# A change to a kernel

A Trainium2 kernel in raw Bass. Each change is traced through the code before it is run; then its result is given, and at the end why.

## The inputs

From the reference program:

~~~python
kernel_name = 'mk_adaln_d2_jaxref_r8_3477c4'
~~~

The reference program's inputs, by name, type and shape:

~~~text
L0_attn_x: float32 [8, 512, 128]
L0_attn_Wq: float32 [128, 128]
L0_attn_bq: float32 [128]
L0_attn_Wk: float32 [128, 128]
L0_attn_bk: float32 [128]
L0_attn_Wv: float32 [128, 128]
L0_attn_bv: float32 [128]
L0_attn_Wo: float32 [128, 128]
L0_attn_bo: float32 [128]
L0_attn_conv_w: float32 [8, 1, 3]
L0_attn_conv_b: float32 [8]
L0_ffn_g1: float32 [128]
L0_ffn_be1: float32 [128]
L0_ffn_mix_w: float32 [128, 128]
L0_ffn_mix_b: float32 [128]
L0_ffn_g2: float32 [128]
L0_ffn_be2: float32 [128]
L0_ffn_router_w: float32 [128, 8]
L0_ffn_w1: float32 [8, 128, 512]
L0_ffn_b1: float32 [8, 512]
L0_ffn_w2: float32 [8, 512, 128]
L0_ffn_b2: float32 [8, 128]
L0_c: float32 [8, 128]
L0_wmod: float32 [128, 768]
L1_attn_in_proj_w: float32 [512, 128]
L1_attn_conv_w: float32 [256, 1, 4]
L1_attn_conv_b: float32 [256]
L1_attn_x_proj_w: float32 [288, 256]
L1_attn_dt_proj_w: float32 [256, 256]
L1_attn_dt_proj_b: float32 [256]
L1_attn_A_log: float32 [256, 16]
L1_attn_D: float32 [256]
L1_attn_out_proj_w: float32 [128, 256]
L1_ffn_router_w: float32 [128, 8]
L1_ffn_router_b: float32 [8]
L1_ffn_w_c_fc: float32 [8, 128, 512]
L1_ffn_b_c_fc: float32 [8, 1, 512]
L1_ffn_w_gate: float32 [8, 128, 512]
L1_ffn_b_gate: float32 [8, 1, 512]
L1_ffn_w_c_proj: float32 [8, 512, 128]
L1_ffn_b_c_proj: float32 [8, 1, 128]
L1_c: float32 [8, 128]
L1_wmod: float32 [128, 768]
~~~

## The kernel

This version passes the check below. Parts that the changes do not touch are left out, as marked.

~~~python
from contextlib import ExitStack
import numpy as np
# ... lines 3 to 9 stand in the diff
P = 128
NT = S // P
HEADS, HD = 8, 16
TOPK = int(S * 0.2)
SCALE = 0.25 * 1.25
W_LO, W_HI = 25.0, 31.0
E, F = 8, 512
FC = F // P
# ... lines 18 to 23 stand in the diff
K_PART = (0, 1, 2, 0, 1, 2, 0, 1)
LOG1P = (0.99999999, -0.49999893, 0.3332971, -0.24951616, 0.19663274, -0.15269667, 0.10543624, -0.05637361,
         0.01954253, -0.00317606)
TILES = NT * HEADS
# ... lines 28 to 35 left out
FULL = (TOPK + 7) // 8
class Signal:
    def __init__(self, sem, per=1, unit=1):
        self.sem, self.per, self.unit, self.n = sem, per, unit, 0
    def up(self, ins):
        ins.then_inc(self.sem, self.unit)
        self.n += 1
        return ins
    def at(self, b, i=0):
        assert b * self.per + i >= 0
        return self.sem, (b * self.per + i + 1) * self.unit
    def all(self, b):
        return self.at(b, self.per - 1)
# ... lines 49 to 51 left out
    def up(self, ins):
        ins.then_inc(self.sem, 1)
        self.n += 1
        return self.n
    def settle(self):
        self.eng.wait_ge(self.sem, self.n)
# ... lines 58 to 60 left out
def emit(nc, ctx, A, out):
    sb = lambda name, shape, dt=F32: ctx.enter_context(nc.sbuf_tensor(name, shape, dt))
    ps = lambda name, shape, dt=F32: ctx.enter_context(nc.psum_tensor(name, shape, dt))
    pe, act, dve, pool, sp = nc.tensor, nc.scalar, nc.vector, nc.gpsimd, nc.sync
    sem = lambda name: ctx.enter_context(nc.semaphore("s_" + name))
    sig = lambda name, per=1, unit=1: Signal(sem(name), per, unit)
    od, oa = Own(dve, sem("dve")), Own(act, sem("act"))
    s_rare = sem("rare")
    ident = sb("ident", [P, P]); ones_block = sb("ones_block", [P, P])
    onehot = sb("onehot", [3 * 32, 32, P], BF16)
    stacker = sb("stacker", [E, 3 * 32])
    fold = sb("fold", [P, 32])
    zero_bf = sb("zero_bf", [P, S], BF16)
    iota_rev = sb("iota_rev", [P, NT, E])
# ... lines 75 to 80 stand in the diff
             ("cT", [P, 2, B]), ("A_log", [P, DC, NS]))
    LATER = (("mix_w", [P, P]), ("g1", [P, 1]), ("be1", [P, 1]), ("g2", [P, 1]), ("be2", [P, 1]), ("mix_b", [P, 1]),
             ("router0", [P, E]), ("router1", [P, E]), ("router1_b", [P, E]), ("b1T", [P, E * FC]), ("bfcT", [P, E * FC]),
             ("bgT", [P, E * FC]), ("b2", [E, D]), ("bproj", [E, D]), ("in_projT", [P, 2 * DI]), ("m_cw", [P, DC, 4]),
             ("m_cb", [P, DC]), ("m_D", [P, DC]), ("x_projT", [P, DC, DI + 6 * NS]), ("dt_projT", [P, DC, DI]),
# ... lines 86 to 96 stand in the diff
    W1, W2 = WF, WP
    upw = [sig(f"upw{s}", 12, 16) for s in range(2)]
    downw = [sig(f"downw{s}", 8, 16) for s in range(2)]
    def up_at(b, layer, e):
        return upw[e % 2].at(b, (e // 2, 4 + 2 * (e // 2) + 1)[layer])
    def down_at(b, layer, e):
        return downw[e % 2].at(b, 4 * layer + e // 2)
    def sp_up_weights(m):
        layer, e = m // E % 2, m % E
        if m >= 2 * E * B:
            return
        for t, name in (((W1, "w1"),), ((WF, "wfc"), (WG, "wgate")))[layer]:
            upw[e % 2].up(sp.dma_start(t[e % 2][:], A[name][e]))
    def sp_down_weights(m):
        layer, e = m // E % 2, m % E
        if m >= 2 * E * B:
            return
        downw[e % 2].up(sp.dma_start(WP[e % 2][:], A[("w2", "wproj")[layer]][e]))
# ... lines 115 to 126 left out
    att, rest = Space("att", 1), Space("rest", 5)
    in_tiles = lambda t: t[:].rearrange("p (a b) -> p a b", b=P)
    xr = [sb(f"xr{i}", [P, NT, D]) for i in range(3)]
# ... lines 130 to 132 left out
    QT = sb("QT", [P, S]); KT = sb("KT", [P, S])
# ... lines 134 to 160 left out
    below, masked, weighed, gathered = sig("below", TILES), sig("masked", TILES), sig("weighed", TILES), sig("gathered", TILES)
    summed, folded, keyed = sig("summed", GROUPS), sig("folded", GROUPS), sig("keyed", GROUPS)
    pooled, pool_ps, padded = sig("pooled"), sig("pool_ps"), sig("padded")
    scored, emph, expd = sig("scored", TILES), sig("emph", TILES), sig("expd", TILES)
    pturned, carried, mixed = sig("pturned", TILES), sig("carried", TILES), sig("mixed", TILES)
    shared, shareT, chosen, divided = sig("shared", NT), sig("shareT", NT), sig("chosen", NT), sig("divided", NT)
    proj_ps, projected, outT, attended = sig("proj_ps"), sig("projected"), sig("outT"), sig("attended")
# ... lines 168 to 206 stand in the diff
        loaded.up(sp.dma_start(wmod, A["wmod"].rearrange("l p n -> p l n")))
        xin.up(sp.dma_start(xr[0][:], A["x"][0].rearrange("(j p) d -> p j d", p=P)))
        for n, _ in LATER:
            late.up(sp.dma_start(wts[n][:], A[n]))
# ... lines 211 to 216 stand in the diff
                                    pattern=[[-1, P]], channel_multiplier=1))
        built.up(pool.memset(halfs[:], -0.5))
        built.up(pool.memset(ones_block[:], 1.0 / (S * W_LO))); pool.wait_ge(*built.at(0, 3))
        ob = ones_block[:].rearrange("p (g d) -> p g d", d=HD)
        built.up(pool.affine_select(out=ob, in_=ob, compare_op=ALU.is_ge, fill=0.0, base=0,
                                    pattern=[[-HD, HEADS], [0, HD]], channel_multiplier=1)); pool.wait_ge(*built.at(0, 4))
        built.up(pool.affine_select(out=ob, in_=ob, compare_op=ALU.is_ge, fill=0.0, base=HD - 1,
                                    pattern=[[HD, HEADS], [0, HD]], channel_multiplier=-1))
        built.up(pool.memset(zero_bf[:], 0.0))
        built.up(pool.memset(ones_col[:], 1.0))
        built.up(pool.memset(minus_big[:], 0.0)); pool.wait_ge(*built.at(0, 8))
        built.up(pool.affine_select(out=minus_big[:], in_=minus_big[:], compare_op=ALU.not_equal, fill=-BIG, base=0,
                                    pattern=[[-1, P]], channel_multiplier=1))
        built.up(pool.memset(fold[:], 0.0)); pool.wait_ge(*built.at(0, 10))
        ff = fold[:].rearrange("p (h d) -> p h d", d=HD)
        for a in range(3):
            built.up(pool.affine_select(out=ff, in_=ff, compare_op=ALU.not_equal, fill=1.0, base=-HD * a,
# ... lines 234 to 239 stand in the diff
        for a in range(3):
            hot.up(pool.affine_select(out=onehot[:], in_=onehot[:], compare_op=ALU.not_equal, fill=1.0, base=-32 * a,
                                      pattern=[[-1, 32], [0, P]], channel_multiplier=1)); pool.wait_ge(*hot.at(0, 2 + 2 * a))
            hot.up(pool.affine_select(out=stacker[:], in_=stacker[:], compare_op=ALU.not_equal, fill=1.0, base=32 * a,
                                      pattern=[[-1, 96]], channel_multiplier=1)); pool.wait_ge(*hot.at(0, 3 + 2 * a))
    def act_setup():
        act.wait_ge(*loaded.all(0))
        siluc.up(act.activation(wts["cT"][:], wts["cT"][:], ACT.Silu))
        siluc.up(act.activation(Aneg[:], wts["A_log"][:], ACT.Exp))
    def pe_setup():
        pe.wait_ge(*loaded.all(0))
        pe.wait_ge(*siluc.at(0, 0))
        for l in range(2):
            for j in range(6):
                mm = pe.matmul(att.bank[l][:, j * B:(j + 1) * B], wmod[:, l, j * P:(j + 1) * P], wts["cT"][:, l, :], start=True, stop=True)
            modp.up(mm)
        bop.up(pe.matmul(att.bank[3][:, 0:1], wts["Wo"][:], wts["bv"][:], start=True, stop=True))
    def dve_setup():
        for n in range(8 * FULL):
# ... lines 259 to 264 stand in the diff
        ready.up(dve.tensor_scalar(Aneg[:], Aneg[:], -1.0, None, ALU.mult))
        ready.up(dve.tensor_scalar(wts["bq"][:], wts["bq"][:], SCALE, None, ALU.mult))
        for l in range(2):
            dve.wait_ge(*modp.at(0, l))
            od.up(dve.tensor_copy(modT[l][:], att.bank[l][:, 0:6 * B].rearrange("p (j b) -> p b j", b=B))); od.settle()
            for j in (1, 4):
                od.up(dve.tensor_scalar(modT[l][:, :, j:j + 1], modT[l][:, :, j:j + 1], 1.0, None, ALU.add))
            od.settle()
            od.up(dve.tensor_scalar(sgn[:], modT[l][:], 0.0, 2.0, ALU.is_ge, ALU.mult)); od.settle()
            od.up(dve.tensor_scalar(sgn[:], sgn[:], 1.0, None, ALU.subtract)); od.settle()
            od.up(dve.tensor_tensor(stA[:], modT[l][:], sgn[:], ALU.mult)); od.settle()
            od.up(dve.tensor_scalar(stA[:], stA[:], 0.25, None, ALU.max)); od.settle()
            od.up(dve.tensor_tensor(modT[l][:, :, 2:3], stA[:, :, 2:3], sgn[:, :, 2:3], ALU.mult))
            ready.up(dve.tensor_tensor(modT[l][:, :, 5:6], stA[:, :, 5:6], sgn[:, :, 5:6], ALU.mult))
            od.settle()
# ... lines 280 to 285 stand in the diff
        eng.wait_ge(*ready.all(0))
        eng.wait_ge(*loaded.all(0))
    def pe_norm(w, b, k):
        yield 1.0
        yield 1.0
        for j in range(NT):
            pe.wait_ge(*w.normal.at(b, k * NT + j))
            mm = pe.transpose(in_tiles(w.bank[0])[:, j, :], w.nrm[:, j, :], ident[:])
# ... lines 294 to 297 left out
    def act_norm(w, b, k, scale, shift, dst):
        yield 1.0
        yield 1.0
        yield 1.0
        yield 1.0
        act.wait_ge(*w.turned.at(b, k))
        w.normed.up(act.activation(dst[:], w.bank[0][:], ACT.Identity, bias=shift, scale=scale))
        yield 2.0
# ... lines 306 to 335 left out
    def sp_stack(b, half):
        sp.wait_ge(*splitted.at(b, half))
        if b or half:
            sp.wait_ge(*stacked.at(b, 6 * half - 1))
# ... lines 340 to 343 left out
        sp.wait_ge(*bounced.at(b, 6 * half + 5))
        if half:
            sp.wait_ge(*below.all(b))
        elif b:
            sp.wait_ge(*scored.all(b - 1))
        for n, dst, order in ((0, ks, K_PART), (1, qs, Q_PART)):
# ... lines 350 to 356 left out
    def pe_prepare(b):
        bk = att.bank
# ... lines 359 to 362 left out
        for j in range(NT):
            mm = pe.matmul(bk[2][:, j * P:(j + 1) * P], att.hT[:, j * P:(j + 1) * P], wts["Wv"][:], start=True, stop=True)
# ... lines 365 to 368 left out
        for j in range(NT):
            mm = pe.transpose(in_tiles(bk[0])[:, j, :], in_tiles(att.c[1])[:, j, :], ident[:])
# ... lines 371 to 374 left out
        for j in range(NT):
            mm = pe.matmul(bk[3][:, 0:P], att.nrm[:, j, :], att.nrm[:, j, :], start=j == 0, stop=j == NT - 1)
        gram_ps.up(mm)
        pe.wait_ge(*qt.at(b))
        for j in range(NT):
            mm = pe.transpose(in_tiles(bk[0])[:, j, :], QT[:, j * P:(j + 1) * P], ident[:])
# ... lines 381 to 396 left out
        for _ in pe_refill(b, 0):
            yield 0.6
    def act_prepare(b):
        bk, mod = att.bank, modT[0][:, b]
# ... lines 401 to 424 left out
        for _ in act_refill(b, 0):
            yield 0.6
    def dve_prepare(b):
        bk, (c0, c1, c2) = att.bank, att.c
# ... lines 429 to 481 left out
        for _ in range(2 * GT):
# ... lines 483 to 485 left out
        for cost in (2.0, 1.0, 1.0, 2.0, 1.0, 1.0, 1.0, 1.0, 1.0, 2.0, 2.0, 1.0, 4.0, 9.0):
            yield cost
        for _ in range(2 * GT):
            yield 0.6
    def sp_prepare(b):
        for cost in (1.0, 1.0, 1.0, 1.0, 2.0, 2.0, 1.0, 1.0, 2.0, 1.0, 1.0, 1.0, 1.0, 1.0, 2.0, 2.0, 1.0):
            yield cost
        yield from sp_stack(b, 0)
        for _ in range(2 * GT):
# ... lines 495 to 535 left out
        for _ in between:
# ... lines 537 to 556 left out
        for _ in between:
# ... lines 558 to 648 left out
        for _ in between:
# ... lines 650 to 659 left out
        for _ in between:
# ... lines 661 to 706 left out
        sl, fl, few = slice(lo, hi), flagf[:, g], flag[:, g]
# ... lines 708 to 774 left out
        for _ in between:
# ... lines 776 to 781 left out
        for _ in between:
# ... lines 783 to 792 left out
        for _ in between:
# ... lines 794 to 799 left out
        for _ in between:
# ... lines 801 to 804 left out
        for cost in (1.0, 1.0, 1.0, 1.0, 4.0, 9.0):
# ... lines 806 to 810 left out
        for cost in (1.0, 1.0, 1.0, 4.0, 9.0):
# ... lines 812 to 833 left out
    def sp_rescale(b):
        if b + 1 < B:
            if b >= 2:
                sp.wait_ge(*sent.at(b - 2))
            xin.up(sp.dma_start(xr[(b + 1) % 3][:], A["x"][b + 1].rearrange("(j p) d -> p j d", p=P)))
        for _ in range(4):
# ... lines 840 to 928 left out
    def pe_project(b):
        bk = att.bank
        pe.wait_ge(*divided.all(b))
# ... lines 932 to 960 left out
    def pe_add(b, n):
        pe.wait_ge(*out0.at(b, n))
        turned_back.up(pe_turn(in_tiles(rest.c[0]), rest.bank[1]))
        yield 1.0
        yield 2.0
    def dve_add(b, n):
        yield 1.0
        dve.wait_ge(*turned_back.at(b, 2 + n))
        added.up(dve.tensor_tensor(xr[b % 3][:], xr[b % 3][:], in_tiles(rest.bank[1]), ALU.add))
        yield 2.0
    def idle_add():
        yield 1.0
        yield 2.0
    def dve_split_stacked(src, last):
        od.up(dve.tensor_copy(cpart[:], src)); od.settle()
        od.up(dve.tensor_tensor(cres[:], src, cpart[:], ALU.subtract)); od.settle()
        od.up(dve.tensor_copy(cmid[:], cres[:])); od.settle()
        od.up(dve.tensor_copy(cpart[32:64], cmid[32:64]))
        last.up(dve.tensor_tensor(cpart[64:96], cres[64:96], cmid[64:96], ALU.subtract))
    def pe_spread(e, bank):
        return pe.matmul(bank[:], onehot[:, e, :], cpart[:], start=True, stop=True)
    def pe_close(bank):
        return pe.matmul(bank[:], zero_bf[:, 0:P], zero_bf[:], start=False, stop=True)
    def bcast(v):
        return v[:].rearrange("p (j a) -> p j a", a=1).broadcast_to([P, NT, E])
    def dve_first_max(src, oh, vmax, scratch):
        od.up(dve.tensor_reduce(vmax[:], src[:], AX.X, ALU.max)); od.settle()
        od.up(dve.tensor_tensor(scratch[:], src[:], bcast(vmax), ALU.is_equal)); od.settle()
        od.up(dve.tensor_tensor(scratch[:], scratch[:], iota_rev[:], ALU.mult)); od.settle()
        od.up(dve.tensor_reduce(sv["m"][:], scratch[:], AX.X, ALU.max)); od.settle()
        od.up(dve.tensor_tensor(oh[:], scratch[:], bcast(sv["m"]), ALU.is_equal)); od.settle()
# ... lines 992 to 996 left out
    def pe_mixture0(b):
        bk, (c0, c1, c2) = rest.bank, rest.c
# ... lines 999 to 1013 left out
        for _ in range(5):
            yield 1.0
        pe.wait_ge(*chosenT.at(b))
# ... lines 1017 to 1020 left out
        pe.wait_ge(*ct_ready.at(b))
# ... lines 1022 to 1027 left out
        mod = modT[0][:, b]
# ... lines 1029 to 1039 left out
        for _ in range(5):
            yield 1.0
        yield 2.0
    def dve_mixture0(b):
        bk, (c0, c1, c2) = rest.bank, rest.c
# ... lines 1045 to 1047 left out
        dve.wait_ge(*turned_back.at(b, 0))
# ... lines 1049 to 1055 left out
        dve.wait_ge(*turned_back.at(b, 1))
# ... lines 1057 to 1069 left out
        od.up(dve.tensor_tensor(sm["lg"][:], sm["p"][:], sm["oh1"][:], ALU.subtract)); od.settle()
# ... lines 1071 to 1075 left out
        dve.wait_ge(*chosenT_ps.at(b))
        ct_ready.up(dve.tensor_copy(CT, bk[1][0:E]))
        yield 1.0
        dve.wait_ge(*stack_ps.at(b, 0))
# ... lines 1080 to 1085 left out
        for _ in range(3):
            yield 1.0
        yield from pool_norm(rest, b, 2)
        for _ in range(7):
            yield 1.0
        yield 2.0
    def pe_experts0(b):
        bk, n_all = rest.bank, E * FC
        pe.wait_ge(*stacks.at(b, 0))
        spread0.up(pe_spread(0, bk[2]))
        yield 1.0
        for n in range(n_all + 3):
            if n >= 3:
                e, c = (n - 3) // FC, (n - 3) % FC
                pe.wait_ge(*weighed0.at(b, n - 3))
                if c == 0:
                    pe.wait_ge(*down_at(b, 0, e))
# ... lines 1103 to 1118 left out
        bk, n_all = rest.bank, E * FC
# ... lines 1120 to 1138 left out
    def dve_experts0(b):
# ... lines 1140 to 1144 left out
        dve.wait_ge(*y0.at(b))
# ... lines 1146 to 1149 left out
        n_all = E * FC
# ... lines 1151 to 1163 left out
    def sp_experts0(b):
        yield 1.0
        for n in range(E * FC + 3):
            if n >= 3 and (n - 3) % FC == FC - 1:
                sp.wait_ge(*down0.at(b, n - 3))
                sp_down_weights(2 * E * b + (n - 3) // FC + 2)
            if n % FC == 0 and 0 < n:
                sp.wait_ge(*up0.at(b, n - 1))
# ... lines 1172 to 1175 left out
    def pe_mamba(b):
        bk = rest.bank
# ... lines 1178 to 1188 left out
        for m in range(DC):
            pe.wait_ge(*xed.at(b, DC - 1))
            if m == 0:
                pe.wait_ge(*split_in.all(b))
# ... lines 1193 to 1201 left out
        pe.wait_ge(*dins.all(b))
        for m in range(DC):
            for k in range(DC):
                mm = pe.matmul(bk[m][:], wts["dt_projT"][:, k, m * P:(m + 1) * P], din[k], start=k == 0, stop=k == DC - 1)
            dt_ps.up(mm)
            yield 1.0
        pe.wait_ge(*stacks.at(b, 1))
        pe.matmul(bk[2][:], zero_bf[:, 0:P], zero_bf[:], start=True, stop=False)
        for _ in range(3 + len(LOG1P) - 1):
# ... lines 1211 to 1213 left out
        bk = rest.bank
# ... lines 1215 to 1235 left out
        for _ in range(DC + 1):
# ... lines 1237 to 1239 left out
        softe.up(act.activation(e, e, ACT.Exp, scale=-1.0))
        for _ in range(2 + len(LOG1P) - 1):
            yield 1.0
        yield 2.0
    def dve_mamba(b):
        bk, c2 = rest.bank, rest.c[2]
        c = ((rest.c[0], rest.c[1]), (rest.c[2], cbs[0]))
        dve.wait_ge(*added.at(b, 0))
# ... lines 1248 to 1264 left out
        dve.wait_ge(*stack_ps.at(b, 1))
# ... lines 1266 to 1287 left out
        for _ in range(2 * DC + 2 * DC):
# ... lines 1289 to 1294 left out
        for _ in range(DC):
# ... lines 1296 to 1298 left out
        for _ in range(3 + len(LOG1P) - 1):
# ... lines 1300 to 1302 left out
    def pe_states(b):
        bk = rest.bank
# ... lines 1305 to 1326 left out
        for k in range(DC):
            yield 1.0
            pe.wait_ge(*yzd.at(b, k))
            mm = pe.matmul(bk[0][:], wts["out_projT"][:, k, :], yz[k], start=k == 0, stop=k == DC - 1)
# ... lines 1331 to 1335 left out
        bk = rest.bank
# ... lines 1337 to 1370 left out
    def dve_states(b):
        bk, (c0, c1, c2) = rest.bank, rest.c
# ... lines 1373 to 1393 left out
        for k in range(DC):
# ... lines 1395 to 1397 left out
            else:
                dve.wait_ge(*addedY.all(b))
# ... lines 1400 to 1405 left out
    def pool_states(b):
# ... lines 1407 to 1428 left out
        for _ in range(DC + 2):
            yield 1.0
        yield from idle_add()
    def pe_mixture1(b):
        bk = rest.bank
        yield from pe_norm(rest, b, 4)
        pe.wait_ge(*rest.normed.at(b, 4))
# ... lines 1436 to 1721 stand in the diff
            costs = [next(e, None) for e in engines]
            assert len(set(costs)) == 1, costs
            if costs[0] is None:
                return
            yield costs[0]
    def prepare(b):
        yield from lockstep(pe_prepare(b), act_prepare(b), dve_prepare(b), pool_prepare(b), sp_prepare(b))
    def attend(b):
# ... lines 1730 to 1732 left out
        yield from lockstep(pe_project(b), act_project(b), dve_project(b))
    def att_turn(b):
        yield from attend(b)
        if b + 1 < B:
            yield from prepare(b + 1)
    def the_rest(b):
        yield from lockstep(pe_mixture0(b), act_mixture0(b), dve_mixture0(b), pool_mixture0(b))
# ... lines 1740 to 1746 stand in the diff
        while first or second:
            if second is None or (first is not None and done_first / first_work <= done_second / second_work):
                cost = next(first, None)
                first, done_first = (first, done_first + cost) if cost is not None else (None, done_first)
            else:
                cost = next(second, None)
                second, done_second = (second, done_second + cost) if cost is not None else (None, done_second)
    ATT_WORK, REST_WORK = 265.0, 320.0
    sp_setup(); pool_setup(); act_setup(); pe_setup(); dve_setup()
    for eng in (pe, act, dve, pool, sp):
        started(eng)
    for _ in prepare(0):
        pass
    pool_one_hots()
# ... lines 1761 to 1766 stand in the diff
        together(att_turn(b + 1), ATT_WORK, the_rest(b), REST_WORK)
    for _ in the_rest(B - 1):
        pass
    sp.wait_ge(*sent.at(B - 1))
# ... lines 1771 to 1811 left out
~~~

## The check

Each version is built for the chip and then run in the instruction-level simulator with its race detector on. The run must end, and the outputs must be finite and agree with the reference within bounds. A version can fail by a data race, a semaphore race, a deadlock, NaN or inf, wrong values, a read of memory that it has not written, or a refusal by the build. The simulator fills memory that was never written with NaN and refuses most reads of bytes that still belong to an earlier tile. The race detector takes semaphore waits and drains, with what follows from them, as order. Queue order serves between TensorE's matmuls and transposes, except in the row-tile case below; on another engine it does not order a compute instruction's write after an earlier compute instruction's read, whatever the distance. It also counts as data races, when nothing orders them, two engines on one PSUM bank and 32-partition quadrant, reads included; two matmuls from different row tiles of one tiling mode into one bank and quadrant; and two Pool instructions in which different Q7 cores both read or both write the same 16 partitions, the cores being counted from each operand's start partition. A wait on an engine's compute instruction covers its earlier compute instructions. Most reads of SBUF or PSUM bytes last written under another tensor's name are refused, padding included.

## Change 1, to the kernel above

~~~diff
--- before.py
+++ after.py
@@ -3,7 +3,7 @@
 import concourse.bass as bass
 from concourse import mybir
 from concourse.alu_op_type import AluOpType as ALU
-F32, BF16, F16, I32 = mybir.dt.float32, mybir.dt.bfloat16, mybir.dt.float16, mybir.dt.int32
+F32, BF16, F16, I32, U32 = mybir.dt.float32, mybir.dt.bfloat16, mybir.dt.float16, mybir.dt.int32, mybir.dt.uint32
 ACT = mybir.ActivationFunctionType
 AX = mybir.AxisListType
 B, S, D = 8, 512, 128
@@ -18,6 +18,9 @@
 DI, NS = 256, 16
 DC = DI // P
 CAP = int(1.2 * 2 * S // E)
+SLOTS = E * CAP
+CHUNKS = (SLOTS + P - 1) // P
+PICKS = 2 * NT
 LN_EPS = 1e-5
 BIG = 1e30
 Q_PART = (0, 0, 0, 1, 1, 1, 2, 2)
@@ -75,6 +78,10 @@
     halfs = sb("halfs", [P, NT])
     minus_big = sb("minus_big", [P, P], BF16)
     ones_col = sb("ones_col", [P, 1])
+    upto = sb("upto", [P, P], BF16); ones_bf = sb("ones_bf", [P, P], BF16)
+    base = sb("base", [P, PICKS, E]); spare = sb("spare", [P, PICKS], U32)
+    slots = nc.dram_tensor("slots", (SLOTS + PICKS * P, D), F32, kind="Internal").ap()
+    results = nc.dram_tensor("results", (CHUNKS * P, D), F32, kind="Internal").ap()
     places = sb("places", [P, 8 * FULL])
     EARLY = (("Wq", [P, P]), ("Wk", [P, P]), ("Wv", [P, P]), ("WoA", [P, P]), ("WoB", [P, P]), ("Wo", [P, P]),
              ("bq", [P, 1]), ("bk", [P, 1]), ("bv", [P, 1]), ("bo", [P, 1]), ("attn_cb", [P, 1]), ("attn_cw", [P, 3]),
@@ -86,11 +93,13 @@
              ("dt_b", [P, DC]), ("out_projT", [P, DC, D]))
     wts = {n: sb("w_" + n, shape) for n, shape in EARLY + LATER}
     loaded, late = sig("loaded", len(EARLY) + 1, 16), sig("late", len(LATER), 16)
-    built, hot, cleared = sig("built", 14), sig("hot", 8), sig("cleared", 8 * FULL + E + 7)
+    built, hot, cleared = sig("built", 18), sig("hot", 8), sig("cleared", 8 * FULL + 2 * E + 7)
     siluc, modp, bop, ready = sig("siluc", 2), sig("modp", 2), sig("bop"), sig("ready", 5)
     modT = [sb(f"modT{l}", [P, B, 6]) for l in range(2)]
     stA = sb("stA", [P, B, 6]); sgn = sb("sgn", [P, B, 6])
     gbo = sb("gbo", [P, B]); bo2 = sb("bo2", [P, 1])
+    gbh = sb("gbh", [P, B]); gbb = sb("gbb", [P, B, E])
+    wiped, turnedP, gbs = sig("wiped", 5, 16), sig("turnedP"), sig("gbs", 2)
     Aneg = sb("Aneg", [P, DC, NS])
     WF = [sb(f"WF_{s}", [P, F]) for s in range(2)]; WG = [sb(f"WG_{s}", [P, F]) for s in range(2)]
     WP = [sb(f"WP_{s}", [P, FC, D]) for s in range(2)]
@@ -168,39 +177,45 @@
     sil2, gat2, hfc2, hg2 = (sb(n, [P, 2, S]) for n in ("sil", "gat", "hfc", "hg"))
     sil, gat, hfc, hg = ([t[:, u] for u in range(2)] for t in (sil2, gat2, hfc2, hg2))
     cbs = [sb(f"cbs{i}", [P, S]) for i in range(4)]
-    sm = {n: sb("sm_" + n, [P, NT, E]) for n in ("lg", "p", "t", "oh1", "oh2", "pw1", "pw2", "c")}
+    sm = {n: sb("sm_" + n, [P, NT, E]) for n in ("lg", "p", "t", "oh1", "oh2", "c")}
     sv = {n: sb("sv_" + n, [P, NT]) for n in ("m", "s", "r", "v1", "v2", "p1", "p2")}
-    CT, WT, OT = hfc[0][0:E], hg[0][0:E], rest.c[1][0:E]
+    CT = hfc[0][0:E]
     cols = sb("cols", [P, 4, DC, S])
-    rows4 = cols[0:E]
-    ohT, pwT, cum, tmpT = (rows4[:, n] for n in range(4))
-    one_row = sil2[0:E].rearrange("e u t -> e (u t)")
     cpart = sb("cpart", [3 * 32, S], BF16); cmid = sb("cmid", [3 * 32, S], BF16)
-    dpart = sb("dpart", [E, S], BF16); cres = sb("cres", [3 * 32, S])
-    junk = rest.c[0]
-    hst = [sb(f"hst{i}", [P, FC]) for i in range(2)]
-    yst = sb("yst", [P, E]); ystT = sb("ystT", [E, D])
+    cres = sb("cres", [3 * 32, S])
+    oh12 = sb("oh12", [P, PICKS, E], BF16)
+    at_f = sb("at_f", [P, PICKS, E]); beyond = sb("beyond", [P, PICKS], I32)
+    slot, goes = sb("slot", [P, PICKS], U32), sb("goes", [P, PICKS], U32)
+    flat = lambda t: t[:].rearrange("p u t -> p (u t)")
+    room = cols[:].rearrange("p n c t -> p (n c t)")
+    tokT, resT = room[:, 0:CHUNKS * P], room[:, 2 * CHUNKS * P:3 * CHUNKS * P]
+    rowsS = room[:, CHUNKS * P:2 * CHUNKS * P].rearrange("p (c d) -> p c d", d=D)
+    back = room[:, 0:PICKS * P].rearrange("p (m d) -> p m d", d=D)
+    wide = FC * CAP
+    prods = [flat(hg2)[:, 0:wide], flat(gat2)[:, 0:wide]]
+    acts = [flat(sil2)[:, 0:wide], flat(hfc2)[:, 0:wide]]
+    hid = [flat(hfc2)[:, wide + u * CAP:wide + (u + 1) * CAP] for u in range(2)]
     xpad = [sb(f"xpad{k}", [P, 3 + S]) for k in range(DC)]
     xi, sz, dl, dtx = (cols[:, n] for n in range(4))
     din, yz = hfc, hg
     bB, cB = cbs[0:2], cbs[2:4]
     dA, dBx, hs, hc = sil, gat + [rest.c[0][:], rest.c[1][:]], hfc, hg
-    turned_back, added = sig("turned_back", 5), sig("added", 3)
+    turned_back, added, out1 = sig("turned_back", 4), sig("added", 2), sig("out1", NT)
     mix_ps, mixd, lg_ps, expl, expld = sig("mix_ps"), sig("mixd"), sig("lg_ps", 2), sig("expl", 2), sig("expld", 2)
-    chosenT, chosenT_ps, ct_ready, stack_ps, stacks = sig("chosenT"), sig("chosenT_ps"), sig("ct_ready"), sig("stack_ps", 3), sig("stacks", 3)
+    chosenT, chosenT_ps, ct_ready, stack_ps, stacks = sig("chosenT"), sig("chosenT_ps"), sig("ct_ready"), sig("stack_ps", 2), sig("stacks", 2)
     spread0, cb0, up0, gated, weighed0, down0 = sig("spread0", E), sig("cb0", E), sig("up0", E * FC), sig("gated", E * FC), sig("weighed0", E * FC), sig("down0", E * FC)
-    y0, out0 = sig("y0"), sig("out0", 3)
+    y0, out0 = sig("y0"), sig("out0", 2)
     proj_in, split_in, conved, xed = sig("proj_in", 4), sig("split_in", 4), sig("conved", 2), sig("xed", 2)
     din_ps, dins, dt_ps, dts = sig("din_ps", 2), sig("dins", 2), sig("dt_ps", 2), sig("dts")
     soft, softe, stepped, y_open, zeroed = sig("soft"), sig("softe"), sig("stepped"), sig("y_open"), sig("zeroed")
     spreadB, spreadC, keptB, keptC = sig("spreadB", NS), sig("spreadC", NS), sig("keptB", NS), sig("keptC", NS)
     decays, inputs, scans, seen, summedY = sig("decays", 2 * NS), sig("inputs", 2 * NS), sig("scans", 2 * NS), sig("seen", 2 * NS), sig("summedY", NS)
     addedY, y_done, yzd, m_ps = sig("addedY", NS), sig("y_done"), sig("yzd", 2), sig("m_ps")
-    rows_ready, rowsT, rows_d, rows_a, wt_ready, ones_set = sig("rows_ready"), sig("rowsT"), sig("rows_d"), sig("rows_a"), sig("wt_ready"), sig("ones_set")
-    spreadW, keptW, spreadS, keptS = sig("spreadW", E), sig("keptW", E), sig("spreadS", E), sig("keptS", E)
-    up1, kept1, up2, joined, tanhs, doubled = (sig(n, E * FC) for n in ("up1", "kept1", "up2", "joined", "tanhs", "doubled"))
-    weighed1, starred, down1 = sig("weighed1", E * FC), sig("starred", E * FC), sig("down1", E * FC)
-    last_ps, lasts, lastT_ps, lastT, y1 = sig("last_ps", E), sig("lasts", E), sig("lastT_ps"), sig("lastT"), sig("y1")
+    picked1, counts1, routed, sent_in, slotted = sig("picked1"), sig("counts1"), sig("routed", 2), sig("sent_in", PICKS, 16), sig("slotted", 1, 16)
+    tok_ps, tok = sig("tok_ps", 3), sig("tok", 3)
+    up1, kept1, joined = (sig(n, E * FC) for n in ("up1", "kept1", "joined"))
+    tanhs, doubled, down1, resd = (sig(n, E) for n in ("tanhs", "doubled", "down1", "resd"))
+    res_ps, res_rows, stored, fetched = sig("res_ps", 3), sig("res_rows", 3), sig("stored", 1, 16), sig("fetched", PICKS, 16)
     def sp_setup():
         for n, _ in EARLY:
             loaded.up(sp.dma_start(wts[n][:], A[n]))
@@ -211,6 +226,10 @@
         for m in range(2):
             sp_up_weights(m)
             sp_down_weights(m)
+        sp.wait_ge(*built.at(0, 6))
+        for n in range(5):
+            wiped.up(sp.dma_start(slots[0:CHUNKS * P].rearrange("(p n r) d -> p n (r d)", p=P, n=5)[:, n],
+                                  zero_bf[:].bitcast(F32)))
     def pool_setup():
         built.up(pool.memset(ident[:], 0.0)); pool.wait_ge(*built.at(0, 0))
         built.up(pool.affine_select(out=ident[:], in_=ident[:], compare_op=ALU.not_equal, fill=1.0, base=0,
@@ -234,6 +253,11 @@
                                         pattern=[[-64, 2], [-1, HD]], channel_multiplier=1))
             if a < 2:
                 pool.wait_ge(*built.at(0, 11 + a))
+        built.up(pool.memset(ones_bf[:], 1.0))
+        built.up(pool.memset(upto[:], 1.0)); pool.wait_ge(*built.at(0, 15))
+        built.up(pool.affine_select(out=upto[:], in_=upto[:], compare_op=ALU.is_ge, fill=0.0, base=0,
+                                    pattern=[[1, P]], channel_multiplier=-1))
+        built.up(pool.iota(spare[:], pattern=[[P, PICKS]], base=SLOTS, channel_multiplier=1))
     def pool_one_hots():
         hot.up(pool.memset(onehot[:], 0.0)); pool.wait_ge(*hot.at(0, 0))
         hot.up(pool.memset(stacker[:], 0.0)); pool.wait_ge(*hot.at(0, 1))
@@ -259,6 +283,7 @@
             cleared.up(dve.memset(places[:, n:n + 1], float(n + 1)))
         for e in range(E):
             cleared.up(dve.memset(iota_rev[:, :, e:e + 1], float(E - e)))
+            cleared.up(dve.memset(base[:, :, e:e + 1], float(CAP * e - 1)))
         for tz in (Vp, Qpad, pool_pad, xpad[0], xpad[1], rexp, cmid):
             cleared.up(dve.memset(tz[:], 0.0))
         dve.wait_ge(*siluc.at(0, 1))
@@ -280,6 +305,13 @@
         dve.wait_ge(*bop.at(0))
         od.up(dve.tensor_tensor(bo2[:], att.bank[3][:, 0:1], wts["bo"][:], ALU.add)); od.settle()
         ready.up(dve.tensor_scalar(gbo[:], modT[0][:, :, 2], bo2[:], None, ALU.mult))
+    def pe_late():
+        turnedP.up(pe.transpose(rest.bank[0][:, 0:E], wts["bproj"][:], ident[0:E, 0:E]))
+    def dve_late():
+        gbs.up(dve.tensor_scalar(gbh[:], modT[1][:, :, 5], 0.5, None, ALU.mult))
+        dve.wait_ge(*turnedP.at(0))
+        gbs.up(dve.tensor_tensor(gbb[:], modT[1][:, :, 5:6].broadcast_to([P, B, E]),
+                                 rest.bank[0][:, 0:E].rearrange("p (a e) -> p a e", a=1).broadcast_to([P, B, E]), ALU.mult))
     def started(eng):
         eng.wait_ge(*built.all(0))
         eng.wait_ge(*cleared.all(0))
@@ -1436,286 +1468,213 @@
         lg_ps.up(pe_router("router1"))
         yield 1.0
         yield 2.5
+        pe.wait_ge(*picked1.at(b))
+        pe.matmul(bk[1][:, 0:PICKS * E], upto[:], oh12[:].rearrange("p m e -> p (m e)"), start=True, stop=False)
+        for m in range(PICKS - 1):
+            n = PICKS - 1 - m
+            mm = pe.matmul(bk[1][:, (m + 1) * E:PICKS * E], ones_bf[:], oh12[:, m:m + 1, :].broadcast_to([P, n, E]),
+                           start=False, stop=m == PICKS - 2)
+        counts1.up(mm)
+        yield 1.0
         yield 2.5
-        pe.wait_ge(*rows_ready.at(b))
-        for bank, name in zip(bk, ("oh1", "oh2", "pw1", "pw2")):
-            for j in range(NT):
-                mm = pe.transpose(in_tiles(bank)[0:E, j, :], sm[name][:, j, :], ident[:])
-        rowsT.up(mm)
-        for _ in range(5):
-            yield 2.5
-        pe.wait_ge(*wt_ready.at(b))
-        stack_ps.up(pe.matmul(bk[2][0:96, :], stacker[:], CT, start=True, stop=True))
-        yield 1.0
-        pe.matmul(bk[3][:], wts["bproj"][:], WT, start=True, stop=False)
+        yield 3.0
+        pe.wait_ge(*slotted.at(b))
+        for n, bank in enumerate((bk[0], bk[1], bk[3])):
+            for c in range(4 * n, min(4 * n + 4, CHUNKS)):
+                mm = pe.transpose(in_tiles(bank)[:, c % 4, :], rowsS[:, c, :], ident[:])
+            tok_ps.up(mm)
         yield 2.0
     def act_mixture1(b):
         bk = rest.bank
-        yield from act_norm(rest, b, 4, modT[1][:, b, 4:5], modT[1][:, b, 3:4], rest.hT)
+        mod = modT[1][:, b]
+        yield from act_norm(rest, b, 4, mod[:, 4:5], mod[:, 3:4], rest.hT)
         yield 1.0
         yield 2.5
         act.wait_ge(*expl.at(b, 1))
         expld.up(act.activation(sv["r"][:], sv["s"][:], ACT.Exp))
+        yield 1.0
         yield 2.5
-        yield 2.5
-        act.wait_ge(*rowsT.at(b))
-        for i in range(2):
-            a = act.activation(pwT[:, i, :], bk[2 + i][0:E], ACT.Copy)
-            (oa.up if i == 0 else rows_a.up)(a)
-        for _ in range(4):
-            yield 2.5
-        yield 1.0
+        yield 3.0
+        for n, bank in enumerate((bk[0], bk[1], bk[3])):
+            w = min(S, CHUNKS * P - n * S)
+            act.wait_ge(*tok_ps.at(b, n))
+            tok.up(act.activation(tokT[:, n * S:n * S + w], bank[:, 0:w], ACT.Identity, bias=mod[:, 3:4], scale=mod[:, 4:5]))
         yield 2.0
     def dve_mixture1(b):
         bk = rest.bank
+        oh1, oh2 = oh12[:, 0:NT], oh12[:, NT:PICKS]
         dve.wait_ge(*added.at(b, 1))
         yield from dve_norm(rest, b, 4, xr[b % 3])
         yield 1.0
         dve.wait_ge(*lg_ps.at(b, 1))
         od.up(dve.tensor_tensor(sm["lg"][:], logits, wts["router1_b"][:].rearrange("p (a e) -> p a e", a=1).broadcast_to([P, NT, E]), ALU.add)); od.settle()
-        dve_first_max(sm["lg"], sm["oh1"], sv["v1"], sm["t"])
-        od.up(dve.scalar_tensor_tensor(sm["p"][:], sm["oh1"][:], -BIG, sm["lg"][:], ALU.mult, ALU.add)); od.settle()
-        dve_first_max(sm["p"], sm["oh2"], sv["v2"], sm["t"])
+        dve_first_max(sm["lg"], oh1, sv["v1"], sm["t"])
+        od.up(dve.scalar_tensor_tensor(sm["p"][:], oh1, -BIG, sm["lg"][:], ALU.mult, ALU.add)); od.settle()
+        dve_first_max(sm["p"], oh2, sv["v2"], sm["t"])
+        picked1.up(dve.tensor_tensor(sm["oh1"][:], oh1, oh2, ALU.add))
         expl.up(dve.tensor_tensor(sv["s"][:], sv["v2"][:], sv["v1"][:], ALU.subtract))
         yield 2.5
-        yield 2.5
+        yield 1.0
+        dve.wait_ge(*counts1.at(b))
+        at = bk[1][:, 0:PICKS * E].rearrange("p (m e) -> p m e", e=E)
+        od.up(dve.scalar_tensor_tensor(at_f[:], at, float(CAP), oh12[:], ALU.is_gt, ALU.mult)); od.settle()
+        od.up(dve.tensor_reduce(beyond[:], at_f[:], AX.X, ALU.add)); od.settle()
+        od.up(dve.scalar_tensor_tensor(at_f[:], at, float(CAP), base[:], ALU.min, ALU.add)); od.settle()
+        od.up(dve.tensor_tensor(at_f[:], at_f[:], oh12[:], ALU.mult)); od.settle()
+        routed.up(dve.tensor_reduce(slot[:], at_f[:], AX.X, ALU.add))
+        dve.wait_ge(*routed.at(b, 0))
+        od.up(dve.tensor_copy(goes[:], slot[:])); od.settle()
+        routed.up(dve.copy_predicated(goes[:], beyond[:], spare[:]))
         dve.wait_ge(*expld.at(b, 1))
         od.up(dve.tensor_scalar(sv["s"][:], sv["r"][:], 1.0, None, ALU.add)); od.settle()
         od.up(dve.reciprocal(sv["p1"][:], sv["s"][:])); od.settle()
-        od.up(dve.tensor_tensor(sv["p2"][:], sv["p1"][:], sv["r"][:], ALU.mult)); od.settle()
-        od.up(dve.tensor_tensor(sm["pw1"][:], sm["oh1"][:], bcast(sv["p1"]), ALU.mult))
-        rows_ready.up(dve.tensor_tensor(sm["pw2"][:], sm["oh2"][:], bcast(sv["p2"]), ALU.mult))
+        od.up(dve.tensor_tensor(sv["p2"][:], sv["p1"][:], sv["r"][:], ALU.mult))
         yield 2.5
-        dve.wait_ge(*rowsT.at(b))
-        for i in range(2):
-            od.up(dve.tensor_copy(ohT[:, i, :], bk[i][0:E]))
-        od.up(dve.memset(one_row, 1.0)); od.settle()
-        yield 2.5
-        fl = lambda v: v.rearrange("e c t -> e (c t)")
-        dve.wait_ge(*rows_a.at(b))
-        od.up(dve.tensor_tensor_scan(fl(cum), one_row, fl(ohT), 0.0, ALU.mult, ALU.add)); od.settle()
-        for dst, test, what in ((CT, ALU.is_le, pwT), (OT, ALU.is_gt, pwT), (dpart, ALU.is_equal, ohT)):
-            od.up(dve.scalar_tensor_tensor(fl(tmpT), fl(cum), float(CAP), fl(what), test, ALU.mult)); od.settle()
-            od.up(dve.tensor_tensor(dst[:], tmpT[:, 0, :], tmpT[:, 1, :], ALU.add)); od.settle()
-            yield 2.5
-        wt_ready.up(dve.tensor_tensor(WT, pwT[:, 0, :], pwT[:, 1, :], ALU.add))
-        yield 1.0
-        dve.wait_ge(*stack_ps.at(b, 2))
-        dve_split_stacked(bk[2][0:96, :], stacks)
+        yield 3.0
         yield 2.0
     def pool_mixture1(b):
         yield from pool_norm(rest, b, 4)
         yield 1.0
-        for _ in range(7):
-            yield 2.5
-        yield 1.0
-        yield 2.0
-    def beside(n, aside):
-        if n >= 3:
-            next(aside, None)
-    def pe_aside(b, third):
-        for e in range(E):
-            if e + 1 < E:
-                yield from pe_weigh(b, e + 1, third)
-            else:
-                for _ in range(3):
-                    yield
-            for _ in range(3):
-                yield
-            pe.wait_ge(*starred.at(b, FC * e + FC - 1))
-            if e + 1 < E:
-                pe.wait_ge(*keptS.at(b, e + 1))
-            else:
-                pe.wait_ge(*lasts.at(b, e - 1))
-            for k in range(FC):
-                mm = pe.matmul(third[:, 0:1], WP[e % 2][:, k, :], hst[e % 2][:, k:k + 1], start=k == 0, stop=k == FC - 1)
-            last_ps.up(mm)
-            yield
-            yield
-    def pe_weigh(b, e, third):
-        if e == 1:
-            pe.wait_ge(*keptS.at(b, 0))
-        if e >= 2:
-            pe.wait_ge(*lasts.at(b, e - 2))
-        spreadW.up(pe_spread(e, third))
-        yield
-        yield
-        pe.wait_ge(*keptW.at(b, e))
-        spreadS.up(pe.matmul(third[:], onehot[0:E, e, :], dpart[:], start=True, stop=True))
-        yield
-    def act_weigh(b, e, third):
-        u = e % 2
-        yield
-        act.wait_ge(*spreadW.at(b, e))
-        if e >= 2:
-            act.wait_ge(*weighed1.at(b, FC * (e - 1) - 1))
-        keptW.up(act.activation(cbs[2 * u][:], third[:], ACT.Copy, scale=0.5))
-        yield
-        yield
-        act.wait_ge(*spreadS.at(b, e))
-        if e >= 2:
-            act.wait_ge(*starred.at(b, FC * (e - 1) - 1))
-        keptS.up(act.activation(cbs[2 * u + 1][:], third[:], ACT.Copy, scale=0.5))
-    def act_aside(b, third):
-        for e in range(E):
-            if e + 1 < E:
-                yield from act_weigh(b, e + 1, third)
-            else:
-                for _ in range(3):
-                    yield
-            for _ in range(5):
-                yield
-    def dve_aside(b, third):
-        for e in range(E):
-            for _ in range(7):
-                yield
-            dve.wait_ge(*last_ps.at(b, e))
-            lasts.up(dve.tensor_copy(yst[:, e:e + 1], third[:, 0:1]))
-            yield
+        yield 2.5
+        yield 1.0
+        yield 2.5
+        pool.wait_ge(*routed.at(b, 1))
+        if b == 0:
+            pool.wait_ge(*wiped.all(0))
+        for m in range(PICKS):
+            sent_in.up(pool.indirect_dma_start(slots, bass.IndirectOffsetOnAxis(ap=goes[:, m:m + 1], axis=0),
+                                               rest.nrm[:, m % NT, :], None))
+        yield 3.0
+        yield 2.0
+    def sp_mixture1(b):
+        for cost in (1.0, 1.0, 1.0, 1.0, 2.0, 1.0, 2.5, 1.0, 2.5):
+            yield cost
+        sp.wait_ge(*sent_in.all(b))
+        slotted.up(sp.dma_start(rowsS, slots[0:CHUNKS * P].rearrange("(c p) d -> p c d", p=P)))
+        yield 3.0
+        yield 2.0
+    STEPS1 = E * FC + 9
     def pe_experts1(b):
-        (hbank, gbank, third), total = rest.bank[0:3], rest.bank[3]
-        n_all = E * FC
-        pe.wait_ge(*stacks.at(b, 2))
-        for _ in pe_weigh(b, 0, third):
-            yield 1.0
-        aside = pe_aside(b, third)
-        for n in range(n_all + 4):
+        bk, n_all = rest.bank, E * FC
+        for n in range(STEPS1):
             e, c = n // FC, n % FC
             if n < n_all:
-                if n:
-                    pe.wait_ge(*kept1.at(b, n - 1))
+                if n == 0:
+                    pe.wait_ge(*tok.at(b, 2))
+                if n >= 2:
+                    pe.wait_ge(*joined.at(b, n - 2))
                 if c == 0:
                     pe.wait_ge(*up_at(b, 1, e))
-                up1.up(pe.matmul(hbank[:], WF[e % 2][:, c * P:(c + 1) * P], rest.hT[:], start=True, stop=True))
-            beside(n, aside)
+                x = tokT[:, e * CAP:(e + 1) * CAP]
+                pe.matmul(bk[n % 2][:, 0:CAP], WF[e % 2][:, c * P:(c + 1) * P], x, start=True, stop=True)
+                up1.up(pe.matmul(bk[n % 2][:, CAP:2 * CAP], WG[e % 2][:, c * P:(c + 1) * P], x, start=True, stop=True))
+            if n >= 7 and (n - 7) % FC == 0 and (n - 7) // FC < E:
+                e = (n - 7) // FC
+                pe.wait_ge(*doubled.at(b, e))
+                pe.wait_ge(*down_at(b, 1, e))
+                if e >= 3:
+                    pe.wait_ge(*resd.at(b, e - 3))
+                for k in range(FC):
+                    mm = pe.matmul(bk[3][:, (e % 3) * CAP:(e % 3 + 1) * CAP], WP[e % 2][:, k, :], acts[e % 2][:, k * CAP:(k + 1) * CAP],
+                                   start=k == 0, stop=k == FC - 1)
+                down1.up(mm)
             yield 1.3
-            if n < n_all:
-                if n:
-                    pe.wait_ge(*joined.at(b, n - 1))
-                up2.up(pe.matmul(gbank[:], WG[e % 2][:, c * P:(c + 1) * P], rest.hT[:], start=True, stop=True))
-            if n >= 3 and n - 3 < n_all:
-                m = n - 3
-                pe.wait_ge(*weighed1.at(b, m))
-                if m % FC == 0:
-                    pe.wait_ge(*down_at(b, 1, m // FC))
-                down1.up(pe.matmul(total[:], WP[m // FC % 2][:, m % FC, :], gat[m % 2], start=False, stop=False))
-            beside(n, aside)
-            yield 1.3
-        yield 2.0
-        pe.wait_ge(*lasts.all(b))
-        lastT_ps.up(pe.transpose(rest.bank[0][0:E, 0:P], yst[:], ident[:]))
-        yield 2.5
-        yield 2.5
-        pe.wait_ge(*lastT.at(b))
-        y1.up(pe.matmul(total[:], ystT[:], OT, start=False, stop=True))
-        yield 2.5
-        yield from pe_add(b, 2)
+        pe.wait_ge(*resd.all(b))
+        for n in range(3):
+            for c in range(4 * n, min(4 * n + 4, CHUNKS)):
+                w = min(P, SLOTS - c * P)
+                mm = pe.transpose(in_tiles(bk[n])[0:w, c % 4, :], resT[:, c * P:c * P + w], ident[:])
+            res_ps.up(mm)
+        yield 3.0
+        yield 5.0
+        yield 5.0
+        yield 2.0
     def act_experts1(b):
-        (hbank, gbank, third), total = rest.bank[0:3], rest.bank[3]
-        n_all = E * FC
-        for _ in act_weigh(b, 0, third):
-            yield 1.0
-        aside = act_aside(b, third)
-        for n in range(n_all + 4):
-            beside(n, aside)
-            yield 1.3
+        bk, n_all = rest.bank, E * FC
+        act.wait_ge(*gbs.all(0))
+        for n in range(STEPS1):
             if n < n_all:
                 act.wait_ge(*up1.at(b, n))
                 if n >= 2:
                     act.wait_ge(*joined.at(b, n - 2))
-                kept1.up(act.activation(hfc[n % 2], hbank[:], ACT.Identity, bias=wts["bfcT"][:, n:n + 1]))
-            if 0 <= n - 1 < n_all:
-                m = n - 1
-                act.wait_ge(*joined.at(b, m))
-                if m >= 2:
-                    act.wait_ge(*starred.at(b, m - 2))
-                    act.wait_ge(*weighed1.at(b, m - 2))
-                tanhs.up(act.activation(sil[m % 2], hg[m % 2], ACT.Tanh, scale=0.5))
-            beside(n, aside)
+                kept1.up(act.activation(hid[n % 2], bk[n % 2][:, 0:CAP], ACT.Identity, bias=wts["bfcT"][:, n:n + 1]))
+            if n >= 4 and (n - 4) % FC == 0 and (n - 4) // FC < E:
+                e = (n - 4) // FC
+                act.wait_ge(*joined.at(b, FC * e + FC - 1))
+                if e >= 2:
+                    act.wait_ge(*down1.at(b, e - 2))
+                tanhs.up(act.activation(acts[e % 2], prods[e % 2], ACT.Tanh, scale=0.5))
+            if n >= 8 and (n - 8) % FC == 0:
+                e = (n - 8) // FC
+                act.wait_ge(*down1.at(b, e))
+                resd.up(act.activation(resT[:, e * CAP:(e + 1) * CAP], bk[3][:, (e % 3) * CAP:(e % 3 + 1) * CAP], ACT.Identity,
+                                       bias=gbb[:, b, e:e + 1], scale=gbh[:, b:b + 1]))
             yield 1.3
-        yield 2.0
-        for _ in range(3):
-            yield 2.5
-        yield from idle_add()
+        for n in range(3):
+            w = min(4, CHUNKS - 4 * n)
+            act.wait_ge(*res_ps.at(b, n))
+            if n < 2:
+                res_rows.up(act.activation(rowsS[:, 4 * n:4 * n + 4, :], in_tiles(bk[n]), ACT.Copy))
+            else:
+                oa.up(act.activation(rowsS[:, 8, :], bk[n][:, 0:P], ACT.Copy))
+                res_rows.up(act.activation(rowsS[0:SLOTS - 9 * P, 9, :], bk[n][0:SLOTS - 9 * P, P:2 * P], ACT.Copy))
+        yield 3.0
+        yield 5.0
+        yield 5.0
+        yield 2.0
     def dve_experts1(b):
-        (hbank, gbank, third), total = rest.bank[0:3], rest.bank[3]
-        n_all = E * FC
-        for _ in range(3):
-            yield 1.0
-        aside = dve_aside(b, third)
-        for n in range(n_all + 4):
-            if 0 <= n - 1 < n_all:
-                m = n - 1
-                dve.wait_ge(*up2.at(b, m))
-                dve.wait_ge(*kept1.at(b, m))
-                if m >= 2:
-                    dve.wait_ge(*doubled.at(b, m - 2))
-                joined.up(dve.scalar_tensor_tensor(hg[m % 2], gbank[:], wts["bgT"][:, m:m + 1], hfc[m % 2], ALU.add, ALU.mult))
-            if 0 <= n - 2 < n_all:
-                m = n - 2
-                dve.wait_ge(*tanhs.at(b, m))
-                doubled.up(dve.scalar_tensor_tensor(sil[m % 2], sil[m % 2], 1.0, hg[m % 2], ALU.add, ALU.mult))
-            beside(n, aside)
+        bk, n_all = rest.bank, E * FC
+        for n in range(STEPS1):
+            if n < n_all:
+                e, c = n // FC, n % FC
+                dve.wait_ge(*kept1.at(b, n))
+                if c == 0 and e >= 2:
+                    dve.wait_ge(*doubled.at(b, e - 2))
+                joined.up(dve.scalar_tensor_tensor(prods[e % 2][:, c * CAP:(c + 1) * CAP], bk[n % 2][:, CAP:2 * CAP],
+                                                   wts["bgT"][:, n:n + 1], hid[n % 2], ALU.add, ALU.mult))
+            if n >= 5 and (n - 5) % FC == 0 and (n - 5) // FC < E:
+                e = (n - 5) // FC
+                dve.wait_ge(*tanhs.at(b, e))
+                doubled.up(dve.scalar_tensor_tensor(acts[e % 2], acts[e % 2], 1.0, prods[e % 2], ALU.add, ALU.mult))
             yield 1.3
-            if 0 <= n - 2 < n_all:
-                m = n - 2
-                e = m // FC
-                dve.wait_ge(*doubled.at(b, m))
-                dve.wait_ge(*keptS.at(b, e))
-                if e >= 2:
-                    dve.wait_ge(*last_ps.at(b, e - 2))
-                if m:
-                    dve.wait_ge(*starred.at(b, m - 1))
-                starred.up(dve.tensor_tensor_reduce(junk[:], sil[m % 2], cbs[2 * (e % 2) + 1][:], 1.0, 0.0, ALU.mult, ALU.add,
-                                                    hst[e % 2][:, m % FC:m % FC + 1]))
-            beside(n, aside)
+        yield 3.0
+        yield 5.0
+        yield 5.0
+        dve.wait_ge(*fetched.all(b))
+        x = xr[b % 3]
+        for i, p in enumerate(("p1", "p2")):
+            for j in range(NT):
+                done = (od if i == 0 else out1).up(dve.scalar_tensor_tensor(x[:, j, :], back[:, i * NT + j, :], sv[p][:, j:j + 1], x[:, j, :],
+                                                                             ALU.mult, ALU.add))
+            if i == 0:
+                od.settle()
+        yield 2.0
+    def pool_experts1(b):
+        for n in range(STEPS1):
             yield 1.3
-        yield 2.0
-        yield 2.5
-        dve.wait_ge(*lastT_ps.at(b))
-        lastT.up(dve.tensor_copy(ystT[:], rest.bank[0][0:E, 0:P]))
-        yield 2.5
-        yield 2.5
-        dve.wait_ge(*y1.at(b))
-        out0.up(dve.tensor_scalar(rest.c[0][:], total[:], modT[1][:, b, 5:6], None, ALU.mult))
-        yield from dve_add(b, 2)
-    def pool_experts1(b):
-        n_all = E * FC
-        for _ in range(3):
-            yield 1.0
-        for n in range(n_all + 4):
+        yield 3.0
+        yield 5.0
+        pool.wait_ge(*stored.at(b))
+        for m in range(PICKS):
+            fetched.up(pool.indirect_dma_start(back[:, m, :], None, results, bass.IndirectOffsetOnAxis(ap=slot[:, m:m + 1], axis=0)))
+        yield 5.0
+        yield 2.0
+    def sp_experts1(b):
+        for n in range(STEPS1):
+            if n % FC == 0 and 0 < n <= E * FC:
+                sp.wait_ge(*up1.at(b, n - 1))
+                sp_up_weights(2 * E * b + E + n // FC + 1)
+            if n >= 8 and (n - 8) % FC == 0:
+                sp.wait_ge(*down1.at(b, (n - 8) // FC))
+                sp_down_weights(2 * E * b + E + (n - 8) // FC + 2)
             yield 1.3
-            if 0 <= n - 2 < n_all:
-                m = n - 2
-                e = m // FC
-                pool.wait_ge(*doubled.at(b, m))
-                pool.wait_ge(*keptW.at(b, e))
-                if m >= 2:
-                    pool.wait_ge(*down1.at(b, m - 2))
-                weighed1.up(pool.tensor_tensor(gat[m % 2], sil[m % 2], cbs[2 * (e % 2)][:], ALU.mult))
-            yield 1.3
-        yield 2.0
-        for _ in range(3):
-            yield 2.5
-        yield from idle_add()
-    def sp_experts1(b):
-        for _ in range(3):
-            yield 1.0
-        for n in range(E * FC + 4):
-            if n % FC == 0 and 0 < n <= E * FC:
-                sp.wait_ge(*up2.at(b, n - 1))
-                sp_up_weights(2 * E * b + E + n // FC + 1)
-            yield 1.3
-            if n % FC == 3 and n > FC:
-                sp.wait_ge(*last_ps.at(b, n // FC - 1))
-                sp.wait_ge(*down1.at(b, n - FC))
-                sp_down_weights(2 * E * b + E + n // FC + 1)
-            yield 1.3
-        yield 2.0
-        for _ in range(3):
-            yield 2.5
-        yield from idle_add()
-        sp.wait_ge(*added.at(b, 2))
+        yield 3.0
+        sp.wait_ge(*res_rows.all(b))
+        stored.up(sp.dma_start(results.rearrange("(c p) d -> p c d", p=P), rowsS))
+        yield 5.0
+        yield 5.0
+        yield 2.0
+        sp.wait_ge(*out1.all(b))
         sent.up(sp.dma_start(out[b].rearrange("(j p) d -> p j d", p=P), xr[b % 3][:]))
     def lockstep(*engines):
         while True:
@@ -1740,7 +1699,7 @@
         yield from lockstep(pe_experts0(b), act_experts0(b), dve_experts0(b), pool_experts0(b), sp_experts0(b))
         yield from lockstep(pe_mamba(b), act_mamba(b), dve_mamba(b), pool_mamba(b))
         yield from lockstep(pe_states(b), act_states(b), dve_states(b), pool_states(b))
-        yield from lockstep(pe_mixture1(b), act_mixture1(b), dve_mixture1(b), pool_mixture1(b))
+        yield from lockstep(pe_mixture1(b), act_mixture1(b), dve_mixture1(b), pool_mixture1(b), sp_mixture1(b))
         yield from lockstep(pe_experts1(b), act_experts1(b), dve_experts1(b), pool_experts1(b), sp_experts1(b))
     def together(first, first_work, second, second_work):
         done_first = done_second = 0.0
@@ -1761,6 +1720,8 @@
     pe.wait_ge(*hot.all(0))
     for eng in (pe, act, dve, pool):
         eng.wait_ge(*late.all(0))
+    pe_late()
+    dve_late()
     for _ in att_turn(0):
         pass
     for b in range(B - 1):
~~~

### Trace

1. Hunks in order.
 - U32 is added, with SLOTS, CHUNKS and PICKS.
 - New tiles: upto, ones_bf, base, spare. New DRAM: slots, results.
 - Counts: built 14→18, cleared +E. New signals: wiped, turnedP, gbs. New tiles: gbh, gbb.
 - Dense-weighting views go. New views lie on cols (room), sil2, gat2, hfc2 and hg2. turned_back becomes 4, added 2, stacks 2, out0 2.
 - Setup gains the wipe DMAs, pool constants, base memsets and the pe_late/dve_late pair.
 - mixture1 now counts, scatters and gathers tokens. experts1 runs on packed tokens with banks 0, 1 and 3, then stores and fetches results.
 - The lockstep of mixture1 gains SP.

2. Constants. CAP = int(1228.8 // 8) = 153, SLOTS = 1224, CHUNKS = 10 (1280 rows), PICKS = 8. slots has 1224+1024 = 2248 rows, and spare reaches 1224+7·128+127 = 2247, which is in bounds. The wipe covers rows 0 to 1279 in five pieces of [128, 256] F32, and zero_bf bitcast has 256 columns, so the sizes match.

3. Setup counts. Pool's built indices: 6 is zero_bf, 13 the last fold select, 14 ones_bf, 15 upto, 16 its select, 17 iota. `built.at(0, 6)` and `built.at(0, 15)` therefore name the right instructions, and the total is 18. cleared gains exactly E memsets.

4. Routing arithmetic. upto keeps t ≥ p, so its matmul gives an inclusive prefix within a 128-token tile. The loop adds column m of oh12 to columns m+1..7: m=0 writes columns 8:64, m=3 writes 32:64, m=6 writes 56:64 and stops. Only the first matmul has start, so the bits behave as an accumulation needs. The order is first picks of all tokens, then second picks, as in the removed scan over (c t).

5. Overflow semantics. Old code gave a token with cum > CAP the output of the token with cum == CAP. New code reads slot = CAP·e − 1 + min(pos, 153), hence the last slot, and scatters overflow tokens to unique spare rows. These agree. The 0.5 of the silu form moved to gbh, and the projection bias goes through gbb times p1 or p2. The values look equivalent.

6. Integer outputs of tensor_reduce (beyond I32, slot U32) are four-byte dtypes holding small exact numbers. Whether the builder objects to them is not printed; nothing shown refuses them. copy_predicated follows `od.settle()`, and its mask and data are complete.

7. Room layout. tokT is 0:1280, rowsS 1280:2560, resT 2560:3840 of 4096; back is 0:1024 over tokT. Does a fetch overwrite tokT while PE reads it? The fetch waits stored, which waits res_rows, which follow res_ps after all the up matmuls. prods and acts use 612 of 1024 columns, hid 612:918, so nothing overlaps.

8. Scatter path. Pool waits routed(b,1) and, for b=0, wiped. SP waits sent_in.all before reading slots. The next batch's scatter follows Pool's wait on stored(b), which is after slotted(b). goes, slot and nrm are rewritten only after DVE's `fetched.all(b)`. Eight scatters hit disjoint rows, one slot per pick. This path is ordered.

9. Chunk 9. Only 72 partitions are written by `rowsS[0:SLOTS - 9 * P, 9, :]`; the other 56 rows keep the slotted DMA's data, which came from wiped rows. No unwritten bytes reach results.

10. Banks 0 and 1 in experts1. PE writes bank n%2 (columns 0:306) after joined(n−2). ACT reads after up1(n), DVE reads after kept1(n). Trips n=0 (after tok(2)), n=2 (after joined(0)) and n=31 (after joined(29)) are all handed over by waits, never two engines at once.

11. Bank 3. Three column ranges of 153 (459 in all) rotate, but every range is in one bank and all quadrants. PE writes it for expert e at n = 4e+7; ACT reads it for expert e at n = 4e+8. PE's printed guard is `pe.wait_ge(*resd.at(b, e - 3))`, which protects columns. Is the write of expert e ordered after the read resd(e−1)? The Trainium skill's page "PSUM — Partial Sum Buffer" says that two engines in one bank and quadrant collide even at disjoint columns.

12. Middle trip, e=3. resd(2) is issued by ACT at n=16. PE writes expert 3 at n=19, in the same step as up matmul 19, which waited joined(17). joined(17) waited kept1(17), issued by ACT at n=17, after resd(2). A wait on an ACT instruction covers earlier ones, so the read is finished. The same chain holds whenever n = 4e+7 ≤ 31, that is e ≤ 6: at e=6, joined(29) covers kept1(29), which follows resd(5) at n=28.

13. Last trip, e=7. PE writes at n=35, where `if n < n_all` is false, so no joined wait is added; the latest one was joined(29). Its waits are doubled(7), the weights, and resd(4). doubled(7) waits tanhs(7), which ACT issues at n=32. In that ACT step, tanhs(7) comes first and `resd.up(...)` for e=6 comes second, since the tanh block precedes the resd block. kept1 has no trip 32. tanhs(7) completing therefore says nothing about resd(6).

14. Other possible orders for that pair. down_at for expert 7 is a DMA that SP issued after down1(5); SP waits nothing of ACT there. DVE's doubled(7) waits only tanhs(7). PE's `resd.all(b)` comes after the write. resd(6) itself waits down1(6), the PE instruction before. So resd(6) reads bank 3, columns 0:153, on all partitions, and the four matmuls of expert 7 write bank 3, columns 153:306, with no order between them.

15. On the usual timing resd(6) would probably end during DVE's 612-element doubled(7), but the detector takes semaphore order, and time does not close the gap.

16. Remaining places. pe_late writes rest.bank[0] and DVE reads it through turnedP; ACT takes gbs.all before use. The result transposes wait resd.all, which covers joined(31) through tanhs(7). Yields match: mixture1 runs 1, 2.5, 1, 2.5, 3, 2 after the norm on all five engines, and experts1 41 × 1.3, then 3, 5, 5, 2. No cycle of waits appears.

17. Weighing. The routing, scatter and value steps close. The unclosed place is the last expert's down projection against resd(6) in bank 3, present in every batch on every schedule as missing order. The forecast is a data race by PSUM bank conflict; the residual doubt is whether the bank rule is applied by semaphore order or by overlap in time.

Verdict before the run: it fails with a data race (chance of passing: 17 in 100).

### Result

The version was refused by the build.

~~~text
ValueError: Not accumulating in float32! This might be a precision bug. Fix or silence `with nc.allow_low_precision(reason=...):`
  line 1711, in together: cost = next(second, None)
  line 1702, in the_rest: yield from lockstep(pe_mixture1(b), act_mixture1(b), dve_mixture1(b), pool_mixture1(b), sp_mixture1(b))
  line 1681, in lockstep: costs = [next(e, None) for e in engines]
  line 1521, in dve_mixture1: od.up(dve.tensor_reduce(beyond[:], at_f[:], AX.X, ALU.add)); od.settle()
~~~

## Why change 1 failed

Another version passed the same check. Against the failing version (the hunks that bear on the fault; 3 others are left out):

~~~diff
--- before.py
+++ after.py
@@ -1518,10 +1518,12 @@
         dve.wait_ge(*counts1.at(b))
         at = bk[1][:, 0:PICKS * E].rearrange("p (m e) -> p m e", e=E)
         od.up(dve.scalar_tensor_tensor(at_f[:], at, float(CAP), oh12[:], ALU.is_gt, ALU.mult)); od.settle()
-        od.up(dve.tensor_reduce(beyond[:], at_f[:], AX.X, ALU.add)); od.settle()
+        with nc.allow_low_precision(reason="whole numbers"):
+            od.up(dve.tensor_reduce(beyond[:], at_f[:], AX.X, ALU.add)); od.settle()
         od.up(dve.scalar_tensor_tensor(at_f[:], at, float(CAP), base[:], ALU.min, ALU.add)); od.settle()
         od.up(dve.tensor_tensor(at_f[:], at_f[:], oh12[:], ALU.mult)); od.settle()
-        routed.up(dve.tensor_reduce(slot[:], at_f[:], AX.X, ALU.add))
+        with nc.allow_low_precision(reason="whole numbers"):
+            routed.up(dve.tensor_reduce(slot[:], at_f[:], AX.X, ALU.add))
         dve.wait_ge(*routed.at(b, 0))
         od.up(dve.tensor_copy(goes[:], slot[:])); od.settle()
         routed.up(dve.copy_predicated(goes[:], beyond[:], spare[:]))
~~~

`od.up(dve.tensor_reduce(beyond[:], at_f[:], AX.X, ALU.add))` adds along the free axis into `beyond`, which is declared `I32`. The builder insists that an add reduction write float32 unless the code opts out: "Not accumulating in float32!". That rule comes from the message. The source `at_f` is F32, so the output dtype is what offends.

The builder raises while it emits the first `the_rest`, before any program exists. The reduce into `slot` (`U32`), three instructions later, breaks the same rule but was never reached. The max reductions in `dve_first_max` write F32 tiles and are not adds.

The repair wraps both reduces in `nc.allow_low_precision(reason="whole numbers")`. This silences the check and changes no arithmetic. The silencing is sound: `oh12` leaves at most one nonzero among the eight summed terms, so `beyond` is 0 or 1. `slot` is `CAP * e - 1` plus a count from 1 to 153, so it runs from 0 to 1223. The Trainium skill's page "VectorE: DVE Perf Modes" gives FP32 internal arithmetic with integers exact only below 2^24, and these values are far below.

On a chip. The build refuses this version, so no program exists and nothing reaches a chip.

The trace in hindsight. Step 6 met the faulty line and dropped it: "four-byte dtypes holding small exact numbers ... nothing shown refuses them". Word width and exactness were taken to settle the matter. The check names "a refusal by the build" as a way to fail, and `ALU.add` into an `I32` tile is printed, so the question the step raised stayed open and belonged in the verdict.

Step 16, "No cycle of waits appears", is also false. `STEPS1` is 41, so at n = 40 the ACT and SP tests `n >= 8 and (n - 8) % FC == 0` give expert 8. `down1.at(b, 8)` then asks for 8b + 9 increments, which only the next batch can supply, and `gbb[:, b, 8:9]` lies past its eight columns.

The bank 3 overlap of steps 13 to 15, expert 7's matmuls against `resd(6)`, follows from the printed waits but was not run. The passing version has neither of these two faults.

To carry over. When a change adds a `tensor_reduce` with `ALU.add`, check the output tile's dtype: this builder refuses an integer output such as `I32` unless `allow_low_precision` surrounds it, even when the sums are exact.
